# A change to a kernel

A Trainium2 kernel in Tile for eight cores. Each change is traced through the code before it is run; then its result is given, and at the end why.

## The inputs

From the reference program:

~~~python
kernel_name = 'mk_decoder_postln_d1_seqx_r8_86984d'
~~~

The reference program's inputs, by name, type and shape, before any split over the cores:

~~~text
x: bfloat16 [32, 56, 128]
ctx_768: bfloat16 [32, 1500, 96]
L0_attn_Wq: bfloat16 [16, 8, 128]
L0_attn_Wk: bfloat16 [4, 8, 128]
L0_attn_Wv: bfloat16 [4, 8, 128]
L0_attn_Wp: bfloat16 [128, 128]
L0_attn_bp: bfloat16 [128]
L0_xattn_Wq: bfloat16 [128, 512]
L0_xattn_Wk: bfloat16 [96, 512]
L0_xattn_Wv: bfloat16 [96, 512]
L0_xattn_Wo: bfloat16 [512, 128]
L0_xattn_bo: bfloat16 [128]
L0_ffn_gate_w: bfloat16 [128, 8]
L0_ffn_w_gate: bfloat16 [8, 128, 256]
L0_ffn_w_up: bfloat16 [8, 128, 256]
L0_ffn_w_down: bfloat16 [8, 256, 128]
L0_ffn_ws_gate: bfloat16 [128, 256]
L0_ffn_ws_up: bfloat16 [128, 256]
L0_ffn_ws_down: bfloat16 [256, 128]
~~~

## The kernel

This version passes the check below.

~~~python
from concourse import mybir
from concourse.masks import make_identity
BF = mybir.dt.bfloat16
HF = mybir.dt.float16
F32 = mybir.dt.float32
ACT = mybir.ActivationFunctionType
ALU = mybir.AluOpType
AX = mybir.AxisListType
NB, T, C = 4, 56, 128
NK, KP, KT, D = 1500, 125, 12, 96
HX = 8
QW = HX * T
EPS = 1e-5
def input_shard_spec():
    m = ("core_a", "core_b", "hbm")
    return {"x": (m, None, None), "ctx_768": (m, None, None)}
def kernel(tc, ins, outs):
    nc = tc.nc
    x_in, ctx_in, out = ins["x"], ins["ctx_768"], outs[0]
    from contextlib import ExitStack
    with ExitStack() as es:
        cst = es.enter_context(tc.sbuf_pool(name="cst", bufs=1))
        wk = es.enter_context(tc.sbuf_pool(name="wk", bufs=2))
        pS = es.enter_context(tc.psum_pool(name="pS", bufs=2))
        pU = es.enter_context(tc.psum_pool(name="pU", bufs=1))
        pM = es.enter_context(tc.psum_pool(name="pM", bufs=3))
        def misc():
            return pM.tile([128, 512], F32, name="misc", tag="misc")
        def miscb():
            return pM.tile([128, 1024], BF, name="miscb", tag="misc")
        def misch():
            return pM.tile([128, 1024], HF, name="misch", tag="misc")
        def big():
            return pS.tile([128, 2, 512], F32, name="big", tag="big")
        ones = cst.tile([128, 512], BF, name="ones")
        nc.vector.memset(ones[:], 1.0)
        xn = cst.tile([128, 2, C], BF, name="xn")
        nc.vector.memset(xn[32:64, :, :], 0.0)
        nc.vector.memset(xn[96:128, :, :], 0.0)
        ctxn = cst.tile([KP, NB, KT, D + 1], BF, name="ctxn")
        nc.vector.memset(ctxn[:, :, :, D : D + 1], 1.0)
        ident = cst.tile([128, 128], BF, name="ident")
        make_identity(nc, ident[:])
        id16 = cst.tile([128, 128], HF, name="id16")
        nc.vector.tensor_copy(id16[:], ident[:])
        xr = x_in[:, :, :].rearrange("(i b) q c -> b q i c", b=2)
        nc.sync.dma_start(out=xn[0:T, :, :], in_=xr[0])
        nc.scalar.dma_start(out=xn[64 : 64 + T, :, :], in_=xr[1])
        wq_n = cst.tile([128, C], BF, name="wq_n")
        wkv_n = cst.tile([64, C], BF, name="wkv_n")
        wp_n = cst.tile([128, C], BF, name="wp_n")
        nc.sync.dma_start(out=wq_n[:], in_=ins["L0_attn_Wq"][:, :, :].rearrange("h d c -> (h d) c"))
        nc.scalar.dma_start(out=wkv_n[0:32, :], in_=ins["L0_attn_Wk"][:, :, :].rearrange("h d c -> (h d) c"))
        nc.sync.dma_start(out=wkv_n[32:64, :], in_=ins["L0_attn_Wv"][:, :, :].rearrange("h d c -> (h d) c"))
        xwq = cst.tile([128, 512], BF, name="xwq")
        xwk = cst.tile([D, 512], BF, name="xwk")
        xwv = cst.tile([D, 512], BF, name="xwv")
        xwo = cst.tile([128, 4, C], BF, name="xwo")
        def load_ctx(b, eng):
            eng.dma_start(out=ctxn[:, b, :, 0:D], in_=ctx_in[b].rearrange("(p t) d -> p t d", t=KT))
        nc.sync.dma_start(out=xwq[:], in_=ins["L0_xattn_Wq"][:, :])
        nc.sync.dma_start(out=xwk[:], in_=ins["L0_xattn_Wk"][:, :])
        load_ctx(0, nc.sync)
        nc.gpsimd.dma_start(out=wp_n[:], in_=ins["L0_attn_Wp"][:, :])
        caus = cst.tile([128, T], BF, name="caus")
        nc.vector.memset(caus[:], 0.0)
        for b in range(2):
            nc.gpsimd.affine_select(
                out=caus[64 * b : 64 * b + 64, :], in_=caus[64 * b : 64 * b + 64, :], pattern=[[1, T]],
                compare_op=ALU.is_ge, fill=-1e30, base=0, channel_multiplier=-1)
        bias = cst.tile([1, 2, C], BF, name="bias")
        nc.gpsimd.dma_start(out=bias[:, 0, :], in_=ins["L0_attn_bp"][:].unsqueeze(0))
        mhalf = cst.tile([128, 1], F32, name="mhalf")
        nc.gpsimd.memset(mhalf[:], -0.5)
        econ = cst.tile([128, 8], F32, name="econ")
        nc.gpsimd.memset(econ[:], 2.718281828459045)
        nc.gpsimd.dma_start(out=xwv[:], in_=ins["L0_xattn_Wv"][:, :])
        nc.gpsimd.dma_start(out=xwo[:], in_=ins["L0_xattn_Wo"][:, :].rearrange("(j p) c -> p j c", p=128))
        nc.gpsimd.dma_start(out=bias[:, 1, :], in_=ins["L0_xattn_bo"][:].unsqueeze(0))
        sel8 = cst.tile([8, 8, 128], BF, name="sel8")
        nc.gpsimd.memset(sel8[:], 0.0)
        nc.gpsimd.affine_select(out=sel8[:], in_=sel8[:], pattern=[[1, 8], [0, 128]],
                                compare_op=ALU.not_equal, fill=1.0, base=0, channel_multiplier=-1)
        for b in range(1, NB):
            load_ctx(b, nc.sync)
        wg = cst.tile([128, 9, 256], BF, name="wg")
        wu = cst.tile([128, 9, 256], BF, name="wu")
        wd = cst.tile([128, 9, 2, C], BF, name="wd")
        gw = cst.tile([128, 8], BF, name="gw")
        nc.sync.dma_start(out=gw[:], in_=ins["L0_ffn_gate_w"][:, :])
        nc.sync.dma_start(out=wg[:, 0:8, :], in_=ins["L0_ffn_w_gate"][:, :, :].rearrange("e h d -> h e d"))
        nc.sync.dma_start(out=wg[:, 8, :], in_=ins["L0_ffn_ws_gate"][:, :])
        nc.sync.dma_start(out=wu[:, 0:8, :], in_=ins["L0_ffn_w_up"][:, :, :].rearrange("e h d -> h e d"))
        nc.sync.dma_start(out=wu[:, 8, :], in_=ins["L0_ffn_ws_up"][:, :])
        nc.sync.dma_start(out=wd[:, 0:8, :, :], in_=ins["L0_ffn_w_down"][:, :, :].rearrange("e (k p) h -> p e k h", p=128))
        nc.sync.dma_start(out=wd[:, 8, :, :], in_=ins["L0_ffn_ws_down"][:, :].rearrange("(k p) h -> p k h", p=128))
        hmask = cst.tile([128, 4], BF, name="hmask")
        gmask = cst.tile([128, 4], BF, name="gmask")
        with nc.allow_low_precision(reason="0/1 sums"):
            nc.vector.tensor_reduce(hmask[:], ident[:].rearrange("p (g h d) -> p h g d", g=4, h=4), axis=AX.XY, op=ALU.add)
            nc.vector.tensor_reduce(gmask[:], ident[:].rearrange("p (g x) -> p g x", g=4), axis=AX.X, op=ALU.add)
        pt = miscb()
        nc.tensor.transpose(pt[:, 0:128], wq_n[:], ident[:])
        nc.tensor.transpose(pt[:, 128:192], wkv_n[:], ident[0:64, 0:64])
        nc.tensor.transpose(pt[:, 256:384], wp_n[:], ident[:])
        for i in range(2):
            nc.tensor.transpose(pt[:, 384 + 128 * i : 512 + 128 * i], xn[:, i, :], ident[:])
        xT = cst.tile([128, 2, 128], BF, name="xT")
        nc.vector.tensor_copy(xT[:].rearrange("p a b -> p (a b)"), pt[:, 384:640])
        wqT = cst.tile([128, 128], BF, name="wqT")
        nc.scalar.copy(wqT[:], pt[:, 0:128])
        wkT = cst.tile([128, 4, 4, 8], BF, name="wkT")
        wvT = cst.tile([128, 32], BF, name="wvT")
        nc.vector.tensor_copy(wkT[:], pt[:, 128:160].rearrange("p (g d) -> p g d", g=4).unsqueeze(2).to_broadcast([128, 4, 4, 8]))
        nc.scalar.copy(wvT[:], pt[:, 160:192])
        wpT = cst.tile([128, C], BF, name="wpT")
        nc.scalar.copy(wpT[:], pt[:, 256:384])
        def layernorm(ps, dst, n):
            st = wk.tile([128, 6], F32, name="st")
            ag = wk.tile([128, 2], F32, name="ag")
            ve = wk.tile([128, 1], F32, name="ve")
            rs = wk.tile([128, 1], F32, name="rs")
            nc.vector.bn_stats(st[:n, :], ps)
            nc.vector.bn_aggr(ag[:n, :], st[:n, :])
            nc.vector.tensor_scalar_add(ve[:n, :], ag[:n, 1:2], EPS)
            nc.gpsimd.tensor_tensor(rs[:n, :], ve[:n, :], mhalf[:n, :], op=ALU.pow)
            nc.vector.tensor_scalar(dst, ps, ag[:n, 0:1], rs[:n, :], op0=ALU.subtract, op1=ALU.mult)
        x1T = cst.tile([128, 2, 128], HF, name="x1T")
        qpT = cst.tile([D, NB, QW], HF, name="qpT")
        M = cst.tile([128, HX, D], HF, name="M")
        VO = cst.tile([D, HX, C], HF, name="VO")
        def selfattn(i):
            pq = misc()
            xTi = xT[:, i, :]
            nc.tensor.matmul(pq[:, 0:128], lhsT=wqT[:], rhs=xTi, start=True, stop=True)
            nc.tensor.matmul(pq[:, 128:256], lhsT=wkT[:].rearrange("p a b c -> p (a b c)"), rhs=xTi, start=True, stop=True)
            nc.tensor.matmul(pq[:, 256:288], lhsT=xTi, rhs=wvT[:], start=True, stop=True)
            qbd = wk.tile([128, 2, 4, T], HF, name="qbd")
            q4 = pq[:, 0:128].rearrange("p (b q) -> p b q", b=2)[:, :, 0:T]
            nc.vector.tensor_tensor(
                qbd[:], q4.unsqueeze(2).to_broadcast([128, 2, 4, T]),
                hmask[:].unsqueeze(1).unsqueeze(3).to_broadcast([128, 2, 4, T]), op=ALU.mult)
            kz = wk.tile([128, 4, 128], HF, name="kz")
            nc.vector.tensor_tensor(
                kz[:], pq[:, 128:256].unsqueeze(1).to_broadcast([128, 4, 128]),
                gmask[:].unsqueeze(2).to_broadcast([128, 4, 128]), op=ALU.mult)
            vr = cst.tile([128, 4, 9], HF, name=f"vr{i}")
            nc.gpsimd.memset(vr[:, :, 8:9], 1.0)
            nc.scalar.copy(vr[:, :, 0:8], pq[:, 256:288].rearrange("p (g d) -> p g d", g=4))
            S = big()
            for b in range(2):
                for j in range(2):
                    o = S[64 * b : 64 * b + 64, j, 0:448]
                    nc.tensor.matmul(o, lhsT=ident[:, 64 * b : 64 * b + 64], rhs=caus[:].unsqueeze(1).to_broadcast([128, 8, T]), start=True, stop=False)
                    for g2 in range(2):
                        g = 2 * j + g2
                        nc.tensor.matmul(
                            S[64 * b : 64 * b + 64, j, 224 * g2 : 224 * g2 + 224],
                            lhsT=kz[:, g, 64 * b : 64 * b + 64],
                            rhs=qbd[:, b, :, :].rearrange("p h q -> p (h q)"), start=False, stop=(g2 == 1))
            P = wk.tile([128, 2, 448], BF, name="P")
            nc.scalar.activation(P[:], S[:, :, 0:448], ACT.Exp, scale=8 ** -0.5)
            nd = big()
            for b in range(2):
                bs = slice(64 * b, 64 * b + 64)
                for h in range(16):
                    nc.tensor.matmul(nd[64 * b : 64 * b + T, b, 9 * h : 9 * h + 9], lhsT=P[bs, h // 8, T * (h % 8) : T * (h % 8) + T], rhs=vr[bs, h // 4, :], start=True, stop=True)
            rd = wk.tile([128, 16], F32, name="rd")
            Z = wk.tile([128, 16, 8], HF, name="Z")
            nc.gpsimd.memset(Z[32:64, :, :], 0.0)
            nc.gpsimd.memset(Z[96:128, :, :], 0.0)
            for b in range(2):
                r = slice(64 * b, 64 * b + T)
                ndv = nd[r, b, 0:144].rearrange("p (h d) -> p h d", d=9)
                nc.vector.reciprocal(rd[r, :], ndv[:, :, 8])
                nc.vector.tensor_tensor(Z[r, :, :], ndv[:, :, 0:8], rd[r, :].unsqueeze(2).to_broadcast([T, 16, 8]), op=ALU.mult)
            pz = misch()
            nc.tensor.transpose(pz[:, 0:128], Z[:].rearrange("p h d -> p (h d)"), id16[:])
            ZT = wk.tile([128, 128], HF, name="ZT")
            nc.vector.tensor_copy(ZT[:], pz[:, 0:128])
            po = misc()
            nc.tensor.matmul(po[:, 0:C], lhsT=xT[:, i, :], rhs=ident[:], start=True, stop=False)
            nc.tensor.matmul(po[:, 0:C], lhsT=ones[0:1, 0:128], rhs=bias[:, 0, :], start=False, stop=False)
            nc.tensor.matmul(po[:, 0:C], lhsT=ZT[:], rhs=wpT[:], start=False, stop=True)
            x1 = wk.tile([128, C], HF, name="x1")
            layernorm(po[:, 0:C], x1[:], 128)
            ptr = misch()
            nc.tensor.transpose(ptr[:, 0:128], x1[:], id16[:])
            nc.vector.tensor_copy(x1T[:, i, :], ptr[:, 0:128])
        def qproj(i):
            qp = big()
            x1v = x1T[:, i, :].rearrange("p (b q) -> p b q", b=2)[:, :, 0:T]
            for h in range(HX):
                nc.tensor.matmul(qp[0:D, h // 4, 112 * (h % 4) : 112 * (h % 4) + 112], lhsT=M[:, h, :], rhs=x1v, start=True, stop=True)
            for j in range(2):
                dst = qpT[:, 2 * i : 2 * i + 2, 224 * j : 224 * j + 224].rearrange("p b (h q) -> p h b q", h=4)
                src = qp[0:D, j, 0:448].rearrange("p (h b q) -> p h b q", h=4, b=2)
                if j == 0:
                    nc.vector.tensor_copy(dst, src)
                else:
                    nc.scalar.copy(dst, src)
        ctxT = cst.tile([D, NB, KT, KP], BF, name="ctxT")
        def ctx_transpose(b):
            for h in range(2):
                p = miscb()
                pv = p[:, 0:768].rearrange("p (t k) -> p t k", k=128)
                for t in range(6):
                    nc.tensor.transpose(pv[0:D, t, 0:KP], ctxn[:, b, 6 * h + t, 0:D], ident[0:KP, 0:KP])
                nc.vector.tensor_copy(ctxT[:, b, 6 * h : 6 * h + 6, :], pv[0:D, :, 0:KP])
        def xweights():
            wt = cst.tile([128, 4, 3, 128], BF, name="wt")
            for k, (w, n) in enumerate(((xwq, 128), (xwk, D), (xwv, D))):
                p = miscb()
                for j in range(4):
                    nc.tensor.transpose(p[:, 128 * j : 128 * j + n], w[0:n, 128 * j : 128 * j + 128], ident[0:n, 0:n])
                src = p[:, 0:512].rearrange("p (j c) -> p j c", j=4)[:, :, 0:n]
                (nc.scalar.copy if k % 2 else nc.vector.tensor_copy)(wt[:, :, k, 0:n], src)
            pm = big()
            for h in range(HX):
                r = slice(64 * (h % 2), 64 * (h % 2) + 64)
                nc.tensor.matmul(pm[:, h % 2, D * (h // 2) : D * (h // 2) + D], lhsT=wt[r, h // 2, 0, :], rhs=wt[r, h // 2, 1, 0:D], start=True, stop=True)
            nc.scalar.copy(M[:].rearrange("p (j t) d -> p t j d", t=2), pm[:, :, 0 : 4 * D].rearrange("p t (j d) -> p t j d", j=4))
            pv = big()
            for h in range(HX):
                r = slice(64 * (h % 2), 64 * (h % 2) + 64)
                nc.tensor.matmul(pv[0:D, h % 2, C * (h // 2) : C * (h // 2) + C], lhsT=wt[r, h // 2, 2, 0:D], rhs=xwo[r, h // 2, :], start=True, stop=True)
            nc.vector.tensor_copy(VO[:].rearrange("p (j t) d -> p t j d", t=2), pv[0:D, :, :].rearrange("p t (j d) -> p t j d", j=4))
        x2T = cst.tile([128, NB, T], HF, name="x2T")
        def cross(b):
            U = pU.tile([128, 512], F32, name="U", tag="U")
            for t2 in range(KT // 2):
                S = big()
                for k in range(2):
                    nc.tensor.matmul(S[0:KP, k, 0:QW], lhsT=ctxT[:, b, 2 * t2 + k, :], rhs=qpT[:, b, :], start=True, stop=True)
                P = wk.tile([KP, 2, QW], BF, name="Px", bufs=4)
                nc.scalar.activation(P[:], S[0:KP, :, 0:QW], ACT.Exp, scale=64 ** -0.5)
                for k in range(2):
                    t = 2 * t2 + k
                    for j in range(4):
                        nc.tensor.matmul(U[0:112, 97 * j : 97 * j + 97], lhsT=P[:, k, 112 * j : 112 * j + 112], rhs=ctxn[:, b, t, :], start=(t == 0 and j == 0), stop=(t == KT - 1), skip_group_check=True)
            return U
        def cross_out(b, U):
            Uv = U[0:112, 0:388].rearrange("p (j d) -> p j d", d=97)
            rd = wk.tile([112, 4], F32, name="rdx")
            nc.vector.reciprocal(rd[:], Uv[:, :, 96])
            Un = wk.tile([112, 4, D], HF, name="Un")
            nc.vector.tensor_tensor(Un[:], Uv[:, :, 0:D], rd[:].unsqueeze(2).to_broadcast([112, 4, D]), op=ALU.mult)
            pu = misch()
            for j in range(4):
                nc.tensor.transpose(pu[0:D, 112 * j : 112 * j + 112], Un[:, j, :], id16[0:112, 0:112])
            UT = wk.tile([D, QW], HF, name="UT")
            nc.vector.tensor_copy(UT[:], pu[0:D, 0:QW])
            po = misc()
            o = po[0:T, 0:C]
            nc.tensor.matmul(o, lhsT=x1T[:, b // 2, 64 * (b % 2) : 64 * (b % 2) + T], rhs=ident[:], start=True, stop=False)
            nc.tensor.matmul(o, lhsT=ones[0:1, 0:T], rhs=bias[:, 1, :], start=False, stop=False)
            for h in range(HX):
                nc.tensor.matmul(o, lhsT=UT[:, T * h : T * h + T], rhs=VO[:, h, :], start=False, stop=(h == HX - 1))
            x2 = wk.tile([T, C], HF, name="x2")
            layernorm(o, x2[:], T)
            p = misch()
            nc.tensor.transpose(p[:, 0:T], x2[:], id16[0:T, 0:T])
            nc.vector.tensor_copy(x2T[:, b, :], p[:, 0:T])
        xw = cst.tile([128, 8, NB, T], HF, name="xw")
        def router(b):
            x2b = x2T[:, b, :]
            pl = misc()
            nc.tensor.matmul(pl[0:T, 0:8], lhsT=x2b, rhs=gw[:], start=True, stop=True)
            lg = wk.tile([T, 8], F32, name="lg")
            nc.vector.tensor_copy(lg[:], pl[0:T, 0:8])
            mx = wk.tile([T, 8], F32, name="mx")
            nc.vector.max(mx[:], lg[:])
            sh = wk.tile([T, 8], F32, name="sh")
            nc.vector.tensor_scalar(sh[:], lg[:], mx[:, 0:1], None, op0=ALU.subtract)
            e = wk.tile([T, 8], F32, name="e")
            nc.gpsimd.tensor_tensor(e[:], econ[0:T, :], sh[:], op=ALU.pow)
            s8 = wk.tile([T, 1], F32, name="s8")
            nc.vector.reduce_sum(s8[:], e[:], axis=AX.X)
            em = wk.tile([T, 8], F32, name="em")
            s2 = wk.tile([T, 1], F32, name="s2")
            nc.vector.scalar_tensor_tensor(em[:], lg[:], mx[:, 1:2], e[:], op0=ALU.is_ge, op1=ALU.mult, accum_out=s2[:])
            dn = wk.tile([T, 1], F32, name="dn")
            nc.vector.scalar_tensor_tensor(dn[:], s8[:], 1e-20, s2[:], op0=ALU.mult, op1=ALU.add)
            rc = wk.tile([T, 1], F32, name="rc")
            nc.vector.reciprocal(rc[:], dn[:])
            w = wk.tile([T, 8], HF, name="w")
            nc.vector.tensor_scalar(w[:], em[:], rc[:], None, op0=ALU.mult)
            pw = misch()
            nc.tensor.transpose(pw[0:8, 0:T], w[:], id16[0:T, 0:T])
            wT = wk.tile([8, T], HF, name="wT")
            nc.vector.tensor_copy(wT[:], pw[0:8, 0:T])
            pb = misc()
            for e_ in range(8):
                nc.tensor.matmul(pb[:, T * e_ : T * e_ + T], lhsT=sel8[:, e_, :], rhs=wT[:], start=True, stop=True)
            nc.vector.tensor_tensor(
                xw[:, :, b, :], pb[:, 0:QW].rearrange("p (e q) -> p e q", e=8),
                x2b.unsqueeze(1).to_broadcast([128, 8, T]), op=ALU.mult)
        def ffn(b0, b1, every, cc_tag):
            n = (b1 - b0) * T
            x2f = x2T[:, b0:b1, :].rearrange("p b q -> p (b q)")
            tiles = [(o, min(112, n - o)) for o in range(0, n, 112)]
            sgs = {}
            order = [8, 0, 1, 2, 3, 4, 5, 6, 7]
            for p in range(5):
                es_ = order[2 * p : 2 * p + 2]
                G = big()
                for i, e in enumerate(es_):
                    for k in range(2):
                        nc.tensor.matmul(G[:, i, n * k : n * k + n], lhsT=wg[:, e, 128 * k : 128 * k + 128], rhs=x2f, start=True, stop=True)
                sg = wk.tile([128, 2, 2 * n], BF, name=f"sg{cc_tag}", bufs=5)
                m = len(es_)
                nc.scalar.activation(sg[:, 0:m, :], G[:, 0:m, 0 : 2 * n], ACT.Silu)
                for i, e in enumerate(es_):
                    sgs[e] = sg[:, i, :]
            y = pU.tile([128, 512], F32, name="y", tag="U")
            for i, (o, w) in enumerate(tiles):
                nc.tensor.matmul(y[0:w, C * i : C * i + C], lhsT=x2f[:, o : o + w], rhs=ident[:], start=(i == 0), stop=False, skip_group_check=True)
            for e in order:
                u = misc()
                xe = x2f if e == 8 else xw[:, e, b0:b1, :].rearrange("p b q -> p (b q)")
                for k in range(2):
                    nc.tensor.matmul(u[:, n * k : n * k + n], lhsT=wu[:, e, 128 * k : 128 * k + 128], rhs=xe, start=True, stop=True)
                hid = wk.tile([128, 2, n], HF, name=f"hid{cc_tag}", bufs=3)
                nc.vector.tensor_tensor(hid[:].rearrange("p k n -> p (k n)"), u[:, 0 : 2 * n], sgs[e], op=ALU.mult)
                for k in range(2):
                    for i, (o, w) in enumerate(tiles):
                        nc.tensor.matmul(y[0:w, C * i : C * i + C], lhsT=hid[:, k, o : o + w], rhs=wd[:, e, k, :], start=False, stop=(e == 7 and k == 1), skip_group_check=True)
            for i, (o, w) in enumerate(tiles):
                layernorm(y[0:w, C * i : C * i + C], every[0:w, i, :], w)
        wtile = pU.tile([128, 512], F32, name="warm", tag="U")
        selfattn(0)
        xweights()
        ctx_transpose(0)
        qproj(0)
        for b in range(NB):
            U = cross(b)
            if b == 0:
                ctx_transpose(1)
                selfattn(1)
                qproj(1)
            if b + 2 < NB:
                ctx_transpose(b + 2)
            cross_out(b, U)
            router(b)
        resA = cst.tile([112, 2, C], BF, name="resA")
        resB = cst.tile([T, 1, C], BF, name="resB")
        nc.gpsimd.memset(resA[:, 1, :], 0.0)
        ffn(0, 3, resA, "A")
        ffn(3, 4, resB, "B")
        for _ in range(26):
            nc.tensor.matmul(wtile[:, 0:256], lhsT=ones[:, 0:128], rhs=ones[:, 0:256], start=True, stop=True)
        evA = cst.tile([112, 8, 2 * C], BF, name="evA")
        evB = cst.tile([T, 8, C], BF, name="evB")
        grp = [list(range(8))]
        of = out[:, :, :].flatten().rearrange("(r t c) -> t r c", r=8, c=C)
        with tc.collective(replica_groups=grp, shared_outs=[evA[:], evB[:]], sems=2) as cc:
            sa, sb = cc.sems
            cc.remote_dma_broadcast_einops(evA[:], resA[:].rearrange("p i c -> p (i c)"), remote_sem=sa, repeat="R p f -> S p R f")
            cc.remote_dma_broadcast_einops(evB[:], resB[:].rearrange("p i c -> p (i c)"), remote_sem=sb, repeat="R p f -> S p R f")
            cc.wait_inc(sa, 16, acquire=[evA[:]])
            cc.wait_inc(sb, 16, acquire=[evB[:]])
        nc.sync.dma_start(out=of[0:112], in_=evA[:, :, 0:C])
        nc.scalar.dma_start(out=of[112:168], in_=evA[0:T, :, C : 2 * C])
        nc.sync.dma_start(out=of[168:224], in_=evB[:])
~~~

## The check

Each version is built for the chip and then run in the instruction-level simulator with its race detector on. The run must end, and the outputs must be finite and agree with the reference within bounds. A version can fail by a data race, a semaphore race, a deadlock, NaN or inf, wrong values, a read of memory that it has not written, or a refusal by the build. The simulator fills memory that was never written with NaN and refuses most reads of bytes that still belong to an earlier tile. Tile gives a tile its slot at its first write; tiles of one tag take their slots in the order in which the code first writes them, while other ready work may be reordered; a deadlock over slots is found when the kernel is built.

## Change 1, to the kernel above

~~~diff
--- before.py
+++ after.py
@@ -22,71 +22,62 @@
         cst = es.enter_context(tc.sbuf_pool(name="cst", bufs=1))
         wk = es.enter_context(tc.sbuf_pool(name="wk", bufs=2))
         pS = es.enter_context(tc.psum_pool(name="pS", bufs=2))
-        pU = es.enter_context(tc.psum_pool(name="pU", bufs=1))
-        pM = es.enter_context(tc.psum_pool(name="pM", bufs=3))
-        def misc():
-            return pM.tile([128, 512], F32, name="misc", tag="misc")
-        def miscb():
-            return pM.tile([128, 1024], BF, name="miscb", tag="misc")
-        def misch():
-            return pM.tile([128, 1024], HF, name="misch", tag="misc")
+        pU = es.enter_context(tc.psum_pool(name="pU", bufs=2))
+        pM = es.enter_context(tc.psum_pool(name="pM", bufs=2))
+        def misc(dt=F32):
+            return pM.tile([128, 512 if dt == F32 else 1024], dt, name="misc", tag="misc")
+        def ubank(dt=F32):
+            return pU.tile([128, 512 if dt == F32 else 1024], dt, name="U", tag="U")
         def big():
             return pS.tile([128, 2, 512], F32, name="big", tag="big")
-        ones = cst.tile([128, 512], BF, name="ones")
-        nc.vector.memset(ones[:], 1.0)
-        xn = cst.tile([128, 2, C], BF, name="xn")
-        nc.vector.memset(xn[32:64, :, :], 0.0)
-        nc.vector.memset(xn[96:128, :, :], 0.0)
-        ctxn = cst.tile([KP, NB, KT, D + 1], BF, name="ctxn")
-        nc.vector.memset(ctxn[:, :, :, D : D + 1], 1.0)
-        ident = cst.tile([128, 128], BF, name="ident")
-        make_identity(nc, ident[:])
-        id16 = cst.tile([128, 128], HF, name="id16")
-        nc.vector.tensor_copy(id16[:], ident[:])
-        xr = x_in[:, :, :].rearrange("(i b) q c -> b q i c", b=2)
-        nc.sync.dma_start(out=xn[0:T, :, :], in_=xr[0])
-        nc.scalar.dma_start(out=xn[64 : 64 + T, :, :], in_=xr[1])
+        xT = cst.tile([128, NB * T], BF, name="xT")
         wq_n = cst.tile([128, C], BF, name="wq_n")
         wkv_n = cst.tile([64, C], BF, name="wkv_n")
         wp_n = cst.tile([128, C], BF, name="wp_n")
-        nc.sync.dma_start(out=wq_n[:], in_=ins["L0_attn_Wq"][:, :, :].rearrange("h d c -> (h d) c"))
-        nc.scalar.dma_start(out=wkv_n[0:32, :], in_=ins["L0_attn_Wk"][:, :, :].rearrange("h d c -> (h d) c"))
-        nc.sync.dma_start(out=wkv_n[32:64, :], in_=ins["L0_attn_Wv"][:, :, :].rearrange("h d c -> (h d) c"))
         xwq = cst.tile([128, 512], BF, name="xwq")
         xwk = cst.tile([D, 512], BF, name="xwk")
         xwv = cst.tile([D, 512], BF, name="xwv")
         xwo = cst.tile([128, 4, C], BF, name="xwo")
+        bcol = cst.tile([128, 2], BF, name="bcol")
+        ctxn = cst.tile([KP, NB, KT, D + 1], BF, name="ctxn")
+        wg = cst.tile([128, 9, 256], BF, name="wg")
+        wu = cst.tile([128, 9, 256], BF, name="wu")
+        wd = cst.tile([128, 9, 2, C], BF, name="wd")
+        gw = cst.tile([128, 8], BF, name="gw")
         def load_ctx(b, eng):
             eng.dma_start(out=ctxn[:, b, :, 0:D], in_=ctx_in[b].rearrange("(p t) d -> p t d", t=KT))
+        nc.scalar.dma_start(out=wq_n[:], in_=ins["L0_attn_Wq"][:, :, :].rearrange("h d c -> (h d) c"))
+        nc.scalar.dma_start(out=wkv_n[0:32, :], in_=ins["L0_attn_Wk"][:, :, :].rearrange("h d c -> (h d) c"))
+        nc.scalar.dma_start(out=wkv_n[32:64, :], in_=ins["L0_attn_Wv"][:, :, :].rearrange("h d c -> (h d) c"))
+        nc.sync.dma_start_transpose(xT[:], x_in[:, :, :].rearrange("b q c -> (b q) c"))
+        warm = cst.tile([128, 8], F32, name="warm")
+        nc.vector.memset(warm[:], 0.0)
+        nc.scalar.activation(warm[:, 0:4], warm[:, 4:8], ACT.Exp)
+        ident = cst.tile([128, 128], BF, name="ident")
+        make_identity(nc, ident[:])
+        ones = cst.tile([128, 512], BF, name="ones")
+        nc.vector.memset(ones[:], 1.0)
+        nc.vector.memset(ctxn[:, :, :, D : D + 1], 1.0)
+        load_ctx(0, nc.sync)
         nc.sync.dma_start(out=xwq[:], in_=ins["L0_xattn_Wq"][:, :])
         nc.sync.dma_start(out=xwk[:], in_=ins["L0_xattn_Wk"][:, :])
-        load_ctx(0, nc.sync)
-        nc.gpsimd.dma_start(out=wp_n[:], in_=ins["L0_attn_Wp"][:, :])
+        nc.sync.dma_start(out=wp_n[:], in_=ins["L0_attn_Wp"][:, :])
         caus = cst.tile([128, T], BF, name="caus")
         nc.vector.memset(caus[:], 0.0)
         for b in range(2):
             nc.gpsimd.affine_select(
                 out=caus[64 * b : 64 * b + 64, :], in_=caus[64 * b : 64 * b + 64, :], pattern=[[1, T]],
                 compare_op=ALU.is_ge, fill=-1e30, base=0, channel_multiplier=-1)
-        bias = cst.tile([1, 2, C], BF, name="bias")
-        nc.gpsimd.dma_start(out=bias[:, 0, :], in_=ins["L0_attn_bp"][:].unsqueeze(0))
+        nc.gpsimd.dma_start(out=bcol[:, 0:1], in_=ins["L0_attn_bp"][:].unsqueeze(1))
+        nc.gpsimd.dma_start(out=bcol[:, 1:2], in_=ins["L0_xattn_bo"][:].unsqueeze(1))
+        nc.gpsimd.dma_start(out=xwv[:], in_=ins["L0_xattn_Wv"][:, :])
+        nc.gpsimd.dma_start(out=xwo[:], in_=ins["L0_xattn_Wo"][:, :].rearrange("(j p) c -> p j c", p=128))
         mhalf = cst.tile([128, 1], F32, name="mhalf")
         nc.gpsimd.memset(mhalf[:], -0.5)
         econ = cst.tile([128, 8], F32, name="econ")
         nc.gpsimd.memset(econ[:], 2.718281828459045)
-        nc.gpsimd.dma_start(out=xwv[:], in_=ins["L0_xattn_Wv"][:, :])
-        nc.gpsimd.dma_start(out=xwo[:], in_=ins["L0_xattn_Wo"][:, :].rearrange("(j p) c -> p j c", p=128))
-        nc.gpsimd.dma_start(out=bias[:, 1, :], in_=ins["L0_xattn_bo"][:].unsqueeze(0))
-        sel8 = cst.tile([8, 8, 128], BF, name="sel8")
-        nc.gpsimd.memset(sel8[:], 0.0)
-        nc.gpsimd.affine_select(out=sel8[:], in_=sel8[:], pattern=[[1, 8], [0, 128]],
-                                compare_op=ALU.not_equal, fill=1.0, base=0, channel_multiplier=-1)
         for b in range(1, NB):
             load_ctx(b, nc.sync)
-        wg = cst.tile([128, 9, 256], BF, name="wg")
-        wu = cst.tile([128, 9, 256], BF, name="wu")
-        wd = cst.tile([128, 9, 2, C], BF, name="wd")
-        gw = cst.tile([128, 8], BF, name="gw")
         nc.sync.dma_start(out=gw[:], in_=ins["L0_ffn_gate_w"][:, :])
         nc.sync.dma_start(out=wg[:, 0:8, :], in_=ins["L0_ffn_w_gate"][:, :, :].rearrange("e h d -> h e d"))
         nc.sync.dma_start(out=wg[:, 8, :], in_=ins["L0_ffn_ws_gate"][:, :])
@@ -94,140 +85,166 @@
         nc.sync.dma_start(out=wu[:, 8, :], in_=ins["L0_ffn_ws_up"][:, :])
         nc.sync.dma_start(out=wd[:, 0:8, :, :], in_=ins["L0_ffn_w_down"][:, :, :].rearrange("e (k p) h -> p e k h", p=128))
         nc.sync.dma_start(out=wd[:, 8, :, :], in_=ins["L0_ffn_ws_down"][:, :].rearrange("(k p) h -> p k h", p=128))
-        hmask = cst.tile([128, 4], BF, name="hmask")
-        gmask = cst.tile([128, 4], BF, name="gmask")
-        with nc.allow_low_precision(reason="0/1 sums"):
-            nc.vector.tensor_reduce(hmask[:], ident[:].rearrange("p (g h d) -> p h g d", g=4, h=4), axis=AX.XY, op=ALU.add)
-            nc.vector.tensor_reduce(gmask[:], ident[:].rearrange("p (g x) -> p g x", g=4), axis=AX.X, op=ALU.add)
-        pt = miscb()
+        id16 = cst.tile([128, 128], HF, name="id16")
+        nc.vector.tensor_copy(id16[:], ident[:])
+        Cm = cst.tile([128, 128], BF, name="Cm")
+        nc.vector.tensor_scalar_add(Cm[:], ident[:], -1.0 / 128)
+        avg = cst.tile([128, 1], BF, name="avg")
+        nc.vector.memset(avg[:], 1.0 / 128)
+        wqT = cst.tile([128, 4, 4, 32], BF, name="wqT")
+        nc.vector.memset(wqT[:], 0.0)
+        wkT = cst.tile([128, 4, 32], BF, name="wkT")
+        nc.vector.memset(wkT[:], 0.0)
+        wvT = cst.tile([128, 32], BF, name="wvT")
+        kT = cst.tile([128, 2, 2, 64], HF, name="kT")
+        nc.vector.memset(kT[:], 0.0)
+        vr = cst.tile([128, 2, 4, 9], HF, name="vr")
+        nc.vector.memset(vr[:, :, :, 8:9], 1.0)
+        sel8 = cst.tile([8, 8, 128], BF, name="sel8")
+        pt = misc(BF)
         nc.tensor.transpose(pt[:, 0:128], wq_n[:], ident[:])
         nc.tensor.transpose(pt[:, 128:192], wkv_n[:], ident[0:64, 0:64])
-        nc.tensor.transpose(pt[:, 256:384], wp_n[:], ident[:])
-        for i in range(2):
-            nc.tensor.transpose(pt[:, 384 + 128 * i : 512 + 128 * i], xn[:, i, :], ident[:])
-        xT = cst.tile([128, 2, 128], BF, name="xT")
-        nc.vector.tensor_copy(xT[:].rearrange("p a b -> p (a b)"), pt[:, 384:640])
-        wqT = cst.tile([128, 128], BF, name="wqT")
-        nc.scalar.copy(wqT[:], pt[:, 0:128])
-        wkT = cst.tile([128, 4, 4, 8], BF, name="wkT")
-        wvT = cst.tile([128, 32], BF, name="wvT")
-        nc.vector.tensor_copy(wkT[:], pt[:, 128:160].rearrange("p (g d) -> p g d", g=4).unsqueeze(2).to_broadcast([128, 4, 4, 8]))
+        nc.vector.tensor_copy(wqT[:, :, :, 0:8], pt[:, 0:128].rearrange("p (g h d) -> p h g d", g=4, h=4))
+        nc.scalar.copy(wkT[:, :, 0:8], pt[:, 128:160].rearrange("p (g d) -> p g d", g=4))
         nc.scalar.copy(wvT[:], pt[:, 160:192])
-        wpT = cst.tile([128, C], BF, name="wpT")
-        nc.scalar.copy(wpT[:], pt[:, 256:384])
+        def rstd(var, n):
+            ve = wk.tile([128, 1], F32, name="ve")
+            rs = wk.tile([128, 1], F32, name="rs")
+            nc.vector.tensor_scalar_add(ve[:n, :], var, EPS)
+            nc.gpsimd.tensor_tensor(rs[:n, :], ve[:n, :], mhalf[:n, :], op=ALU.pow)
+            return rs[:n, :]
+        def ln_t(po, n, bias, dst):
+            sq = wk.tile([128, 112], BF, name="sq")
+            nc.scalar.activation(sq[:, :n], po, ACT.Square, bias=bias)
+            zb = wk.tile([128, 112], F32, name="zb")
+            nc.vector.tensor_scalar(zb[:, :n], po, bias, None, op0=ALU.add)
+            pv = misc()
+            nc.tensor.matmul(pv[0:n, 0:1], lhsT=sq[:, :n], rhs=avg[:], start=True, stop=True)
+            ve = wk.tile([128, 1], F32, name="ve")
+            rs = wk.tile([128, 1], HF, name="rs16")
+            nc.vector.tensor_scalar_add(ve[:n, :], pv[0:n, 0:1], EPS)
+            nc.gpsimd.tensor_tensor(rs[:n, :], ve[:n, :], mhalf[:n, :], op=ALU.pow)
+            pb = misc()
+            nc.tensor.matmul(pb[:, 0:n], lhsT=rs[:n, :].to_broadcast([n, 128]), rhs=id16[0:n, 0:n], start=True, stop=True)
+            nc.vector.tensor_tensor(dst, zb[:, :n], pb[:, 0:n], op=ALU.mult)
         def layernorm(ps, dst, n):
             st = wk.tile([128, 6], F32, name="st")
             ag = wk.tile([128, 2], F32, name="ag")
-            ve = wk.tile([128, 1], F32, name="ve")
-            rs = wk.tile([128, 1], F32, name="rs")
             nc.vector.bn_stats(st[:n, :], ps)
             nc.vector.bn_aggr(ag[:n, :], st[:n, :])
-            nc.vector.tensor_scalar_add(ve[:n, :], ag[:n, 1:2], EPS)
-            nc.gpsimd.tensor_tensor(rs[:n, :], ve[:n, :], mhalf[:n, :], op=ALU.pow)
-            nc.vector.tensor_scalar(dst, ps, ag[:n, 0:1], rs[:n, :], op0=ALU.subtract, op1=ALU.mult)
-        x1T = cst.tile([128, 2, 128], HF, name="x1T")
+            rs = rstd(ag[:n, 1:2], n)
+            nc.vector.tensor_scalar(dst, ps, ag[:n, 0:1], rs, op0=ALU.subtract, op1=ALU.mult)
+        x1T = cst.tile([128, NB * T], HF, name="x1T")
         qpT = cst.tile([D, NB, QW], HF, name="qpT")
         M = cst.tile([128, HX, D], HF, name="M")
         VO = cst.tile([D, HX, C], HF, name="VO")
-        def selfattn(i):
+        WpC = cst.tile([64, 2, C], HF, name="WpC")
+        bias = cst.tile([128, 2], F32, name="bias")
+        def selfattn_scores(i):
+            xTi = xT[:, 112 * i : 112 * i + 112]
             pq = misc()
-            xTi = xT[:, i, :]
-            nc.tensor.matmul(pq[:, 0:128], lhsT=wqT[:], rhs=xTi, start=True, stop=True)
-            nc.tensor.matmul(pq[:, 128:256], lhsT=wkT[:].rearrange("p a b c -> p (a b c)"), rhs=xTi, start=True, stop=True)
-            nc.tensor.matmul(pq[:, 256:288], lhsT=xTi, rhs=wvT[:], start=True, stop=True)
-            qbd = wk.tile([128, 2, 4, T], HF, name="qbd")
-            q4 = pq[:, 0:128].rearrange("p (b q) -> p b q", b=2)[:, :, 0:T]
-            nc.vector.tensor_tensor(
-                qbd[:], q4.unsqueeze(2).to_broadcast([128, 2, 4, T]),
-                hmask[:].unsqueeze(1).unsqueeze(3).to_broadcast([128, 2, 4, T]), op=ALU.mult)
-            kz = wk.tile([128, 4, 128], HF, name="kz")
-            nc.vector.tensor_tensor(
-                kz[:], pq[:, 128:256].unsqueeze(1).to_broadcast([128, 4, 128]),
-                gmask[:].unsqueeze(2).to_broadcast([128, 4, 128]), op=ALU.mult)
-            vr = cst.tile([128, 4, 9], HF, name=f"vr{i}")
-            nc.gpsimd.memset(vr[:, :, 8:9], 1.0)
-            nc.scalar.copy(vr[:, :, 0:8], pq[:, 256:288].rearrange("p (g d) -> p g d", g=4))
-            S = big()
+            for h in range(4):
+                nc.tensor.matmul(pq[:, 112 * h : 112 * h + 112], lhsT=wqT[:, h, :, :].rearrange("p g d -> p (g d)"), rhs=xTi, start=True, stop=True)
+            pk = misc()
+            nc.tensor.matmul(pk[:, 0:112], lhsT=wkT[:].rearrange("p g d -> p (g d)"), rhs=xTi, start=True, stop=True)
+            for b in range(2):
+                nc.tensor.matmul(pk[64 * b : 64 * b + T, 128:160], lhsT=xT[:, 112 * i + T * b : 112 * i + T * b + T], rhs=wvT[:], start=True, stop=True)
+            qT = wk.tile([128, 4, 112], HF, name="qT")
+            nc.vector.tensor_copy(qT[:, 0:2, :].rearrange("p h n -> p (h n)"), pq[:, 0:224])
+            nc.scalar.copy(qT[:, 2:4, :].rearrange("p h n -> p (h n)"), pq[:, 224:448])
+            nc.vector.tensor_copy(kT[:, i, :, 0:T], pk[:, 0:112].rearrange("p (b q) -> p b q", b=2))
+            for b in range(2):
+                r = slice(64 * b, 64 * b + T)
+                nc.vector.tensor_copy(vr[r, i, :, 0:8], pk[r, 128:160].rearrange("p (g d) -> p g d", g=4))
+            P = wk.tile([128, 4, 224], BF, name="P")
+            for gp in range(2):
+                S = big()
+                for g2 in range(2):
+                    for b in range(2):
+                        nc.tensor.matmul(S[64 * b : 64 * b + 64, g2, 0:224], lhsT=ident[:, 64 * b : 64 * b + 64], rhs=caus[:].unsqueeze(1).to_broadcast([128, 4, T]), start=True, stop=False)
+                for g2 in range(2):
+                    g = 2 * gp + g2
+                    r = slice(32 * g, 32 * g + 32)
+                    for b in range(2):
+                        nc.tensor.matmul(S[64 * b : 64 * b + 64, g2, 0:224], lhsT=kT[r, i, b, :], rhs=qT[r, :, T * b : T * b + T], start=False, stop=True, tile_position=(32 * g, 64 * b))
+                nc.scalar.activation(P[:, 2 * gp : 2 * gp + 2, :], S[:, :, 0:224], ACT.Exp, scale=8 ** -0.5)
+            return P
+        def selfattn_out(i, P):
+            nd = big()
+            for j in range(8):
+                for b in range(2):
+                    r = slice(64 * b, 64 * b + T)
+                    nc.tensor.matmul(nd[0:112, b, 9 * j : 9 * j + 9], lhsT=P[r, j // 2, 112 * (j % 2) : 112 * (j % 2) + 112], rhs=vr[r, i, j // 2, :], start=True, stop=True)
+            ndv = nd[0:112, :, 0:72].rearrange("p b (j d) -> p b j d", d=9)
+            rd = wk.tile([112, 2, 8], F32, name="rd")
+            Z = wk.tile([112, 2, 8, 8], HF, name="Z")
+            nc.vector.reciprocal(rd[:], ndv[:, :, :, 8])
+            nc.vector.tensor_tensor(Z[:], ndv[:, :, :, 0:8], rd[:].unsqueeze(3).to_broadcast([112, 2, 8, 8]), op=ALU.mult)
+            pz = misc(HF)
+            for b in range(2):
+                nc.tensor.transpose(pz[0:64, 112 * b : 112 * b + 112], Z[:, b, :, :].rearrange("p j d -> p (j d)"), id16[0:112, 0:112])
+            ZT = wk.tile([64, 2, 2, T], HF, name="ZT")
+            nc.vector.tensor_copy(ZT[:].rearrange("p h b q -> p b h q"), pz[0:64, 0:224].rearrange("p (b h q) -> p b h q", b=2, h=2))
+            po = misc()
+            nc.tensor.matmul(po[:, 0:112], lhsT=Cm[:], rhs=xT[:, 112 * i : 112 * i + 112], start=True, stop=False)
+            for h2 in range(2):
+                nc.tensor.matmul(po[:, 0:112], lhsT=WpC[:, h2, :], rhs=ZT[:, h2, :, :].rearrange("p b q -> p (b q)"), start=False, stop=(h2 == 1))
+            ln_t(po[:, 0:112], 112, bias[:, 0:1], x1T[:, 112 * i : 112 * i + 112])
+        def wp_weights():
+            p = misc()
+            for h2 in range(2):
+                nc.tensor.matmul(p[0:64, C * h2 : C * h2 + C], lhsT=wp_n[:].rearrange("c (j t d) -> c t j d", t=2, d=8)[:, h2, :, :], rhs=Cm[:], start=True, stop=True)
+            nc.tensor.matmul(p[:, 256:258], lhsT=Cm[:], rhs=bcol[:], start=True, stop=True)
+            nc.vector.tensor_copy(WpC[:].rearrange("p a c -> p (a c)"), p[0:64, 0:256])
+            nc.vector.tensor_copy(bias[:], p[:, 256:258])
+        def qproj(i):
+            qp = big()
+            for h in range(HX):
+                nc.tensor.matmul(qp[0:D, h // 4, 112 * (h % 4) : 112 * (h % 4) + 112], lhsT=M[:, h, :], rhs=x1T[:, 112 * i : 112 * i + 112], start=True, stop=True)
             for b in range(2):
                 for j in range(2):
-                    o = S[64 * b : 64 * b + 64, j, 0:448]
-                    nc.tensor.matmul(o, lhsT=ident[:, 64 * b : 64 * b + 64], rhs=caus[:].unsqueeze(1).to_broadcast([128, 8, T]), start=True, stop=False)
-                    for g2 in range(2):
-                        g = 2 * j + g2
-                        nc.tensor.matmul(
-                            S[64 * b : 64 * b + 64, j, 224 * g2 : 224 * g2 + 224],
-                            lhsT=kz[:, g, 64 * b : 64 * b + 64],
-                            rhs=qbd[:, b, :, :].rearrange("p h q -> p (h q)"), start=False, stop=(g2 == 1))
-            P = wk.tile([128, 2, 448], BF, name="P")
-            nc.scalar.activation(P[:], S[:, :, 0:448], ACT.Exp, scale=8 ** -0.5)
-            nd = big()
-            for b in range(2):
-                bs = slice(64 * b, 64 * b + 64)
-                for h in range(16):
-                    nc.tensor.matmul(nd[64 * b : 64 * b + T, b, 9 * h : 9 * h + 9], lhsT=P[bs, h // 8, T * (h % 8) : T * (h % 8) + T], rhs=vr[bs, h // 4, :], start=True, stop=True)
-            rd = wk.tile([128, 16], F32, name="rd")
-            Z = wk.tile([128, 16, 8], HF, name="Z")
-            nc.gpsimd.memset(Z[32:64, :, :], 0.0)
-            nc.gpsimd.memset(Z[96:128, :, :], 0.0)
-            for b in range(2):
-                r = slice(64 * b, 64 * b + T)
-                ndv = nd[r, b, 0:144].rearrange("p (h d) -> p h d", d=9)
-                nc.vector.reciprocal(rd[r, :], ndv[:, :, 8])
-                nc.vector.tensor_tensor(Z[r, :, :], ndv[:, :, 0:8], rd[r, :].unsqueeze(2).to_broadcast([T, 16, 8]), op=ALU.mult)
-            pz = misch()
-            nc.tensor.transpose(pz[:, 0:128], Z[:].rearrange("p h d -> p (h d)"), id16[:])
-            ZT = wk.tile([128, 128], HF, name="ZT")
-            nc.vector.tensor_copy(ZT[:], pz[:, 0:128])
-            po = misc()
-            nc.tensor.matmul(po[:, 0:C], lhsT=xT[:, i, :], rhs=ident[:], start=True, stop=False)
-            nc.tensor.matmul(po[:, 0:C], lhsT=ones[0:1, 0:128], rhs=bias[:, 0, :], start=False, stop=False)
-            nc.tensor.matmul(po[:, 0:C], lhsT=ZT[:], rhs=wpT[:], start=False, stop=True)
-            x1 = wk.tile([128, C], HF, name="x1")
-            layernorm(po[:, 0:C], x1[:], 128)
-            ptr = misch()
-            nc.tensor.transpose(ptr[:, 0:128], x1[:], id16[:])
-            nc.vector.tensor_copy(x1T[:, i, :], ptr[:, 0:128])
-        def qproj(i):
-            qp = big()
-            x1v = x1T[:, i, :].rearrange("p (b q) -> p b q", b=2)[:, :, 0:T]
-            for h in range(HX):
-                nc.tensor.matmul(qp[0:D, h // 4, 112 * (h % 4) : 112 * (h % 4) + 112], lhsT=M[:, h, :], rhs=x1v, start=True, stop=True)
-            for j in range(2):
-                dst = qpT[:, 2 * i : 2 * i + 2, 224 * j : 224 * j + 224].rearrange("p b (h q) -> p h b q", h=4)
-                src = qp[0:D, j, 0:448].rearrange("p (h b q) -> p h b q", h=4, b=2)
-                if j == 0:
-                    nc.vector.tensor_copy(dst, src)
-                else:
-                    nc.scalar.copy(dst, src)
+                    src = qp[0:D, j, 0:448].rearrange("p (h b q) -> p h b q", h=4, b=2)[:, :, b, :]
+                    dst = qpT[:, 2 * i + b, 224 * j : 224 * j + 224].rearrange("p (h q) -> p h q", h=4)
+                    (nc.scalar.copy if j else nc.vector.tensor_copy)(dst, src)
         ctxT = cst.tile([D, NB, KT, KP], BF, name="ctxT")
         def ctx_transpose(b):
             for h in range(2):
-                p = miscb()
+                p = misc(BF)
                 pv = p[:, 0:768].rearrange("p (t k) -> p t k", k=128)
                 for t in range(6):
                     nc.tensor.transpose(pv[0:D, t, 0:KP], ctxn[:, b, 6 * h + t, 0:D], ident[0:KP, 0:KP])
                 nc.vector.tensor_copy(ctxT[:, b, 6 * h : 6 * h + 6, :], pv[0:D, :, 0:KP])
-        def xweights():
-            wt = cst.tile([128, 4, 3, 128], BF, name="wt")
-            for k, (w, n) in enumerate(((xwq, 128), (xwk, D), (xwv, D))):
-                p = miscb()
+        wt = cst.tile([128, 4, 3, 128], BF, name="wt")
+        def xw_transpose(k, w, n, eng):
+            p = ubank(BF)
+            for j in range(4):
+                nc.tensor.transpose(p[:, 128 * j : 128 * j + n], w[0:n, 128 * j : 128 * j + 128], ident[0:n, 0:n])
+            eng(wt[:, :, k, 0:n], p[:, 0:512].rearrange("p (j c) -> p j c", j=4)[:, :, 0:n])
+        def m_weights():
+            xw_transpose(0, xwq, 128, nc.scalar.copy)
+            xw_transpose(1, xwk, D, nc.vector.tensor_copy)
+            for t in range(2):
+                pm = ubank()
+                r = slice(64 * t, 64 * t + 64)
                 for j in range(4):
-                    nc.tensor.transpose(p[:, 128 * j : 128 * j + n], w[0:n, 128 * j : 128 * j + 128], ident[0:n, 0:n])
-                src = p[:, 0:512].rearrange("p (j c) -> p j c", j=4)[:, :, 0:n]
-                (nc.scalar.copy if k % 2 else nc.vector.tensor_copy)(wt[:, :, k, 0:n], src)
-            pm = big()
-            for h in range(HX):
-                r = slice(64 * (h % 2), 64 * (h % 2) + 64)
-                nc.tensor.matmul(pm[:, h % 2, D * (h // 2) : D * (h // 2) + D], lhsT=wt[r, h // 2, 0, :], rhs=wt[r, h // 2, 1, 0:D], start=True, stop=True)
-            nc.scalar.copy(M[:].rearrange("p (j t) d -> p t j d", t=2), pm[:, :, 0 : 4 * D].rearrange("p t (j d) -> p t j d", j=4))
-            pv = big()
-            for h in range(HX):
-                r = slice(64 * (h % 2), 64 * (h % 2) + 64)
-                nc.tensor.matmul(pv[0:D, h % 2, C * (h // 2) : C * (h // 2) + C], lhsT=wt[r, h // 2, 2, 0:D], rhs=xwo[r, h // 2, :], start=True, stop=True)
-            nc.vector.tensor_copy(VO[:].rearrange("p (j t) d -> p t j d", t=2), pv[0:D, :, :].rearrange("p t (j d) -> p t j d", j=4))
+                    nc.tensor.matmul(pm[:, D * j : D * j + D], lhsT=wt[r, j, 0, :], rhs=wt[r, j, 1, 0:D], start=True, stop=True)
+                (nc.scalar.copy if t else nc.vector.tensor_copy)(M[:].rearrange("p (j t) d -> p t j d", t=2)[:, t], pm[:, 0 : 4 * D].rearrange("p (j d) -> p j d", j=4))
+        def vo_weights():
+            ws = wk.tile([128, 4], F32, name="ws")
+            nc.vector.reduce_sum(ws[:], xwo[:], axis=AX.X)
+            nc.vector.tensor_scalar(ws[:], ws[:], 1.0 / C, None, op0=ALU.mult)
+            xwoC = cst.tile([128, 4, C], HF, name="xwoC")
+            nc.vector.tensor_tensor(xwoC[:], xwo[:], ws[:].unsqueeze(2).to_broadcast([128, 4, C]), op=ALU.subtract)
+            xw_transpose(2, xwv, D, nc.vector.tensor_copy)
+            for t in range(2):
+                pv = ubank()
+                r = slice(64 * t, 64 * t + 64)
+                for j in range(4):
+                    nc.tensor.matmul(pv[0:D, C * j : C * j + C], lhsT=wt[r, j, 2, 0:D], rhs=xwoC[r, j, :], start=True, stop=True)
+                nc.vector.tensor_copy(VO[:].rearrange("p (j t) d -> p t j d", t=2)[:, t], pv[0:D, :].rearrange("p (j d) -> p j d", j=4))
         x2T = cst.tile([128, NB, T], HF, name="x2T")
         def cross(b):
-            U = pU.tile([128, 512], F32, name="U", tag="U")
+            U = ubank()
             for t2 in range(KT // 2):
                 S = big()
                 for k in range(2):
@@ -245,22 +262,16 @@
             nc.vector.reciprocal(rd[:], Uv[:, :, 96])
             Un = wk.tile([112, 4, D], HF, name="Un")
             nc.vector.tensor_tensor(Un[:], Uv[:, :, 0:D], rd[:].unsqueeze(2).to_broadcast([112, 4, D]), op=ALU.mult)
-            pu = misch()
+            pu = misc(HF)
             for j in range(4):
                 nc.tensor.transpose(pu[0:D, 112 * j : 112 * j + 112], Un[:, j, :], id16[0:112, 0:112])
             UT = wk.tile([D, QW], HF, name="UT")
             nc.vector.tensor_copy(UT[:], pu[0:D, 0:QW])
             po = misc()
-            o = po[0:T, 0:C]
-            nc.tensor.matmul(o, lhsT=x1T[:, b // 2, 64 * (b % 2) : 64 * (b % 2) + T], rhs=ident[:], start=True, stop=False)
-            nc.tensor.matmul(o, lhsT=ones[0:1, 0:T], rhs=bias[:, 1, :], start=False, stop=False)
+            nc.tensor.matmul(po[:, 0:T], lhsT=id16[:], rhs=x1T[:, T * b : T * b + T], start=True, stop=False)
             for h in range(HX):
-                nc.tensor.matmul(o, lhsT=UT[:, T * h : T * h + T], rhs=VO[:, h, :], start=False, stop=(h == HX - 1))
-            x2 = wk.tile([T, C], HF, name="x2")
-            layernorm(o, x2[:], T)
-            p = misch()
-            nc.tensor.transpose(p[:, 0:T], x2[:], id16[0:T, 0:T])
-            nc.vector.tensor_copy(x2T[:, b, :], p[:, 0:T])
+                nc.tensor.matmul(po[:, 0:T], lhsT=VO[:, h, :], rhs=UT[:, T * h : T * h + T], start=False, stop=(h == HX - 1))
+            ln_t(po[:, 0:T], T, bias[:, 1:2], x2T[:, b, :])
         xw = cst.tile([128, 8, NB, T], HF, name="xw")
         def router(b):
             x2b = x2T[:, b, :]
@@ -285,7 +296,7 @@
             nc.vector.reciprocal(rc[:], dn[:])
             w = wk.tile([T, 8], HF, name="w")
             nc.vector.tensor_scalar(w[:], em[:], rc[:], None, op0=ALU.mult)
-            pw = misch()
+            pw = misc(HF)
             nc.tensor.transpose(pw[0:8, 0:T], w[:], id16[0:T, 0:T])
             wT = wk.tile([8, T], HF, name="wT")
             nc.vector.tensor_copy(wT[:], pw[0:8, 0:T])
@@ -312,7 +323,7 @@
                 nc.scalar.activation(sg[:, 0:m, :], G[:, 0:m, 0 : 2 * n], ACT.Silu)
                 for i, e in enumerate(es_):
                     sgs[e] = sg[:, i, :]
-            y = pU.tile([128, 512], F32, name="y", tag="U")
+            y = ubank()
             for i, (o, w) in enumerate(tiles):
                 nc.tensor.matmul(y[0:w, C * i : C * i + C], lhsT=x2f[:, o : o + w], rhs=ident[:], start=(i == 0), stop=False, skip_group_check=True)
             for e in order:
@@ -327,19 +338,25 @@
                         nc.tensor.matmul(y[0:w, C * i : C * i + C], lhsT=hid[:, k, o : o + w], rhs=wd[:, e, k, :], start=False, stop=(e == 7 and k == 1), skip_group_check=True)
             for i, (o, w) in enumerate(tiles):
                 layernorm(y[0:w, C * i : C * i + C], every[0:w, i, :], w)
-        wtile = pU.tile([128, 512], F32, name="warm", tag="U")
-        selfattn(0)
-        xweights()
+        P0 = selfattn_scores(0)
+        wp_weights()
+        selfattn_out(0, P0)
+        m_weights()
         ctx_transpose(0)
         qproj(0)
+        P1 = selfattn_scores(1)
+        selfattn_out(1, P1)
+        ctx_transpose(1)
+        vo_weights()
+        nc.gpsimd.memset(sel8[:], 0.0)
+        nc.gpsimd.affine_select(out=sel8[:], in_=sel8[:], pattern=[[1, 8], [0, 128]],
+                                compare_op=ALU.not_equal, fill=1.0, base=0, channel_multiplier=-1)
         for b in range(NB):
             U = cross(b)
             if b == 0:
-                ctx_transpose(1)
-                selfattn(1)
                 qproj(1)
-            if b + 2 < NB:
-                ctx_transpose(b + 2)
+                ctx_transpose(2)
+                ctx_transpose(3)
             cross_out(b, U)
             router(b)
         resA = cst.tile([112, 2, C], BF, name="resA")
@@ -347,8 +364,6 @@
         nc.gpsimd.memset(resA[:, 1, :], 0.0)
         ffn(0, 3, resA, "A")
         ffn(3, 4, resB, "B")
-        for _ in range(26):
-            nc.tensor.matmul(wtile[:, 0:256], lhsT=ones[:, 0:128], rhs=ones[:, 0:256], start=True, stop=True)
         evA = cst.tile([112, 8, 2 * C], BF, name="evA")
         evB = cst.tile([T, 8, C], BF, name="evB")
         grp = [list(range(8))]
~~~

### Trace

**Step 1. Hunks in order.**
- Pools: `pU` goes from 1 to 2 bufs and `pM` from 3 to 2. `misc(dt)` and `ubank(dt)` replace the three misc helpers and the named U tiles.
- Loads: `xn` goes. `xT` becomes [128, 224], filled by `dma_start_transpose`. `bcol` [128,2] replaces the row bias. `warm` is a small SBUF tile.
- Constants: `Cm`, `avg`, zero-padded `wqT` and `wkT`, `kT`, one `vr`. `sel8` is filled later.
- Layer norm: `ln_t` works with channels on partitions.
- Attention: split into scores and out, with 32-row tiles. `wp_weights`, `m_weights` and `vo_weights` are new.
- `qproj`, `cross_out`: `x1T` is [128, 224], indexed by `112 * i` and by `T * b`.
- Main order: batch-group 1 attention moves ahead of `cross`. The `wtile` matmuls go.

**Step 2. PSUM space.** `big` takes 2 banks × 2 = 4, `U` 2 and `misc` 2, so 8 banks, exactly the count of the Trainium skill's PSUM page. A BF or HF tile of 1024 elements is 2 KiB, one bank. SBUF growth is under 1 KiB in a kernel far from full.

**Step 3. The transposed load.** `x_in` flattens to [224, 128] and `xT` is [128, 224]. The DMA page asks for 2-byte data, an HWDGE issuer, an SBUF destination and a partition count that is a multiple of 16. 224 is 14 × 16, and sync issues it. The data is 2-byte, since sync DMAs cannot cast and the earlier code loaded x into BF the same way. It is the only transposing DMA, so no second stream exists. The sends come at the end of the dataflow, and Tile serialises transposes against remote-DMA sends.

**Step 4. Are padded rows written?** `wqT[:, :, :, 0:8]` is filled over a zero memset of all 32, and likewise `wkT`. So q for inner head h sits on partitions 32g+0..7, with zeros on the other 24. `kT` is zeroed and its columns 0:56 are written; columns 56..63 stay zero. `vr` rows 56..63 hold no data in 0:8, but the reader uses `r = slice(64 * b, 64 * b + T)`, 56 rows. Nothing unwritten is read.

**Step 5. Scores, i=0.** `pq` takes four 112-column outputs, 448 in all. `pk` holds 0:112 and, at rows 0 and 64, columns 128:160. Each `start=True` clears bits, not data, so the earlier columns survive.

For gp=0, the causal matmuls with K=128 write `S[64b:64b+64, g2, 0:224]` for both banks and both halves. Does the b=1 start clear the b=0 bits before accumulation? The skill's zero region is bank × written quadrants. b=0 owns quadrants 0-1 and b=1 owns 2-3, so the bits stand. Then `kT[r, i, b, :]` with K=32 adds: g=0 to bank 0, g=1 to bank 1.

**Step 6. Can two row tiles write one bank at once?** The PSUM page makes that a collision. In gp=0, row tile 0 writes bank 0 only and row tile 32 writes bank 1 only. In gp=1, tiles 64 and 96 again have a bank each, in the other `big` tile. The two b halves of one bank share a row tile and differ in column tile, which is allowed. The preceding causal matmul spans all four row groups, so it is not a disjoint row tile running beside the 32-row one. `tile_position=(32 * g, 64 * b)` equals the operands' start partitions and the output's start, as the tensor page requires, including 96.

In `nd`, b=0 rows 0..55 write bank 0 and b=1 rows 64..119 write bank 1. In `m_weights` and `vo_weights`, t=0 and t=1 have separate `ubank` tiles. No shared bank remains.

**Step 7. Head order.** Column block j of `nd` reads `P[r, j // 2, 112 * (j % 2) ...]`, so partition h2·56+q is head 4(j//2)+2(j%2)+h2 = 2j+h2. For j=0, 3, 7 the pairs are (0,1), (6,7), (14,15). `Z[:, b]` is 64 columns of (j d), and its transpose gives 64 × 112 with columns (h2 q). `ZT` is stored as (h b q) from a (b h q) source, matching both sides of the rearrange. `WpC` splits `(j t d)` with t = h2, the same order. The old rows `h d` agree.

**Step 8. The 3-D stationary operand.** `wp_n[:]...[:, h2, :, :]` is [128, 8, 8] with steps 16 and 1, giving 64 columns for `p[0:64, ...]`. Would the builder refuse a two-dimensional free pattern? Dim 0 steps one row, and later dims are element steps, which the SBUF page says an operand carries. Whether the builder compares shapes by free size is not printed; the risk stays small but open.

**Step 9. Mathematics of `ln_t`.** Cm = I − 1/128, and both values are exact in bf16. Residual, projection and bias are all multiplied by Cm, so the mean over channels is zero and the variance is the mean square. In `cross_out` the residual is `x1T`, already zero-mean up to fp16 rounding; `VO` uses `xwoC`, centred over C, and bias column 1 is centred. `pv[0:n, 0:1]` sums squares times 1/128. `pb` is rs broadcast: row n of `id16` picks rs[n] for column n on all 128 partitions. `zb` reads `po` once, and the final product has one PSUM input. Rounding of squares to bf16 averages over 128 terms, and rs in fp16 costs about 2^-11, both small. The pow runs on GpSimd from two SBUF operands into SBUF, so no PSUM reaches it.

**Step 10. Do two misc slots deadlock?** In `selfattn_out` the order is pz, po, pv, pb. pv takes pz's slot after the `ZT` copy. pb needs po's slot, freed when `sq` and `zb` have read it; neither waits on pb. `cross_out` has pu, po, pv, pb and closes the same way. The router's pl, pw and pb are each evacuated before the slot is needed again. For tag U, `cross` holds one tile while nothing later claims U before `cross_out` reads it, except the next `cross` or, after the last `cross`, the `y` of `ffn(0, 3)`, which takes the second slot. `ffn` uses y twice, one slot each.

**Step 11. Order of producers.** `WpC` and `bias` are written by `wp_weights()` before `selfattn_out(0)`. `M` is written before `qproj(0)`, and `VO` before the first `cross_out`. `ctxT[:, 2]` and `[:, 3]` are transposed at b=0, and `[:, 1]` before the loop. `qproj(1)` writes `qpT[:, 2]` and `[:, 3]` before `cross(2)`. `sel8` is filled before `router(0)`. `M[...][:, t]` yields [128, 4, 96] against `pm[:, 0:384]`, heads 2j+t, as before. For `qproj`, source and destination are both [96, 4, 56].

**Step 12. Small DMAs.** `bcol` gets two [128,1] writes of 2 bytes into different bytes, so there is no overlap. Both land before the matmul that reads `bcol`, which depends on both. The removed `wtile` had no reader, so no wait is lost.

**Step 13. Weighing.** No certain fault emerged. The riskiest access is the 32-row matmul into `S`; it is closed by the bank index `g2` changing with the row tile and by quadrant-wise bits. Residual doubt sits with builder checks on the strided `lhsT` and the explicit tile position. The forecast is that the version would pass, and a build refusal is the likeliest alternative.

Verdict before the run: it passes the check (chance of passing: 77 in 100).

### Result

The version was refused by the build.

~~~text
AssertionError: matmul: the stationary operand (lhsT) lowers to [[128, 128], [16, 8], [1, 8]], which must be a [K, M] pattern with exactly one free dimension (got 3 dims including the partition dim); slice or rearrange lhsT so its free dims merge (the compiler back end: "RHS AP can only have one free dimension")
~~~

## Why change 1 failed

Another version passed the same check. Against the failing version:

~~~diff
--- before.py
+++ after.py
@@ -192,8 +192,10 @@
             ln_t(po[:, 0:112], 112, bias[:, 0:1], x1T[:, 112 * i : 112 * i + 112])
         def wp_weights():
             p = misc()
+            wp_r = cst.tile([128, 2, 8, 8], BF, name="wp_r")
+            nc.vector.tensor_copy(wp_r[:], wp_n[:].rearrange("c (j t d) -> c t j d", t=2, d=8))
             for h2 in range(2):
-                nc.tensor.matmul(p[0:64, C * h2 : C * h2 + C], lhsT=wp_n[:].rearrange("c (j t d) -> c t j d", t=2, d=8)[:, h2, :, :], rhs=Cm[:], start=True, stop=True)
+                nc.tensor.matmul(p[0:64, C * h2 : C * h2 + C], lhsT=wp_r[:, h2, :, :].rearrange("p j d -> p (j d)"), rhs=Cm[:], start=True, stop=True)
             nc.tensor.matmul(p[:, 256:258], lhsT=Cm[:], rhs=bcol[:], start=True, stop=True)
             nc.vector.tensor_copy(WpC[:].rearrange("p a c -> p (a c)"), p[0:64, 0:256])
             nc.vector.tensor_copy(bias[:], p[:, 256:258])
~~~

The fault is the stationary operand in `wp_weights`: `wp_n[:].rearrange("c (j t d) -> c t j d", t=2, d=8)[:, h2, :, :]`. `wp_n` has 128 elements per partition, so d steps 1, t steps 8 and j steps 2 × 8 = 16. Fixing t leaves `[[128, 128], [16, 8], [1, 8]]`: runs of 8 elements, 16 apart. For the two free dims to merge into one of 64, j would have to step 8. The output wants 64 rows, and the element count agrees; only the pattern is illegal.

The rule comes from the message: `lhsT` must lower to [K, M] with exactly one free dimension. The printed Trainium skill pages describe operands as up to 4-D patterns.

The passing version copies the same view into `wp_r` with `nc.vector.tensor_copy`, where the several free dims were accepted. `wp_r[:, h2, :, :]` is then 8 × 8 contiguous elements, and `"p j d -> p (j d)"` merges them to step 1, count 64. That cures the operand and keeps the head order. The message names the operand shape exactly, and only this operand in the change has it.

On a chip. The build refuses this version, so no program exists and nothing reaches a chip.

The trace in hindsight. Step 8 found the right operand, its shape [128, 8, 8] and its steps 16 and 1, then let it through. It reasoned "Dim 0 steps one row, and later dims are element steps, which the SBUF page says an operand carries". That page speaks of operands in general and its 4-D encoding is no licence for every operand of a matmul. The step left the builder's view "small but open", and step 13 ranked the 32-row matmul into `S` as riskier.

The printed code gave a hint: other multi-dim stationary views, such as `wqT[:, h, :, :].rearrange("p g d -> p (g d)")`, `wkT[:].rearrange("p g d -> p (g d)")` and `Z[:, b, :, :].rearrange("p j d -> p (j d)")`, are flattened first, and each is contiguous. `wp_n` alone is passed unmerged, and 16 ≠ 8 × 1 shows that it cannot merge. Step 13's "No certain fault emerged" fell with it. The recounts of PSUM banks, head order and slot order in steps 2, 7 and 10 agree with the code.

To carry over. When a matmul's `lhsT` becomes a slice of a rearranged tile, write its [step, count] list and check that the free dims merge into one (outer step = inner step × inner count); a matching element count is not enough.
